# A change to a kernel

A Trainium2 kernel in Tile. Each change is traced through the code before it is run; then its result is given, and at the end why.

## The inputs

From the reference program:

~~~python
kernel_name = 'mk_sandwich_d1_jaxref_r8_a41854'
_drawn_inputs = setup_inputs
def setup_inputs(seed: int=0):
    np.random.seed(seed)
    _w = jnp.asarray
    def _L0_attn_setup():
        import jax, jax.numpy as jnp
        import numpy as np
        from jax import lax
        D_MODEL = 128
        STATE_DIM = 64
        BATCH = 4
        SEQ_LEN = 1024
        def _cayley_eigenvalues(a_params, n):
            half = n // 2
            a_full = jnp.zeros((n,), dtype=a_params.dtype)
            a_full = a_full.at[1:half + 1].set(a_params)
            a_full = a_full.at[half + 1:].set(-a_params[::-1][:n - half - 1])
            a_hat = jnp.fft.fft(a_full)
            omega = jnp.imag(a_hat)
            ones = jnp.ones_like(omega)
            num = lax.complex(ones, -omega)
            den = lax.complex(ones, omega)
            return num / den
        key = jax.random.key(seed)
        k1, k2, k3, k4 = jax.random.split(key, 4)
        u = jax.random.normal(k1, (BATCH, SEQ_LEN, D_MODEL), dtype=jnp.float32)
        a_params = jax.random.normal(k2, (STATE_DIM // 2,), dtype=jnp.float32) * 0.1
        B_w = jax.random.normal(k3, (STATE_DIM, D_MODEL), dtype=jnp.float32) / np.sqrt(D_MODEL)
        C_w = jax.random.normal(k4, (D_MODEL, STATE_DIM), dtype=jnp.float32) / np.sqrt(STATE_DIM)
        D = jnp.ones((D_MODEL,), dtype=jnp.float32)
        return {'u': u, 'a_params': a_params, 'B_w': B_w, 'C_w': C_w, 'D': D}
    _L0_attn_in = _L0_attn_setup()
    def _L0_ffn_setup():
        import jax, jax.numpy as jnp
        import numpy as np
        B, S, H = (2, 128, 128)
        E, F = (8, 512)
        GATE_TEMP = 0.1
        key = jax.random.key(seed)
        ks = jax.random.split(key, 6)
        s_h = 1.0 / np.sqrt(H)
        s_f = 1.0 / np.sqrt(F)
        return {'hidden_states': jax.random.normal(ks[0], (B, S, H), dtype=jnp.float32), 'w_router': jax.random.normal(ks[1], (H, E), dtype=jnp.float32) * s_h, 'w_gating': jax.random.normal(ks[2], (H, E), dtype=jnp.float32) * s_h, 'w_gate': jax.random.normal(ks[3], (E, H, F), dtype=jnp.float32) * s_h, 'w_up': jax.random.normal(ks[4], (E, H, F), dtype=jnp.float32) * s_h, 'w_down': jax.random.normal(ks[5], (E, F, H), dtype=jnp.float32) * s_f}
    _L0_ffn_in = _L0_ffn_setup()
    _d = {'L0_attn_u': _L0_attn_in['u'], 'L0_attn_a_params': _L0_attn_in['a_params'], 'L0_attn_B_w': _L0_attn_in['B_w'], 'L0_attn_C_w': _L0_attn_in['C_w'], 'L0_attn_D': _L0_attn_in['D'], 'L0_ffn_w_router': _L0_ffn_in['w_router'], 'L0_ffn_w_gating': _L0_ffn_in['w_gating'], 'L0_ffn_w_gate': _L0_ffn_in['w_gate'], 'L0_ffn_w_up': _L0_ffn_in['w_up'], 'L0_ffn_w_down': _L0_ffn_in['w_down']}
    _x0 = _d['L0_attn_u']
    _d['L0_attn_u'] = jax.random.normal(jax.random.fold_in(jax.random.key(seed), 1), (16, 512, 128), dtype=_x0.dtype)
    del _x0
    return _d
def setup_inputs(seed=0):
    import zlib
    import numpy as np
    out = dict(_drawn_inputs(seed))
    spreads = {'L0_attn_D': (1.0, 0.2)}
    factors = {}
    for name, (base, spread) in spreads.items():
        noise = np.random.default_rng([zlib.crc32(name.encode()), seed]).standard_normal(out[name].shape)
        drawn = base * np.exp(spread * noise) if base else spread * noise
        out[name] = jnp.asarray(drawn.astype(out[name].dtype))
    for name, factor in factors.items():
        out[name] = (out[name] * factor).astype(out[name].dtype)
    return out
~~~

## The kernel

This version passes the check below.

~~~python
import math
from contextlib import ExitStack
import numpy as np
import concourse.bass as bass
import concourse.tile as tile
from concourse import mybir
from concourse._compat import with_exitstack
from concourse.masks import make_identity
F32 = mybir.dt.float32
F32R = mybir.dt.float32r
AF = mybir.ActivationFunctionType
ALU = mybir.AluOpType
AX = mybir.AxisListType
PSUM = bass.MemoryType.PSUM
DRAM = bass.MemoryType.DRAM
P = 128
T = 512
NT = T // P
D = 128
N = 64
E = 8
F = 512
NF = F // P
LAG = 3
LN_EPS = 1e-5
def sine_table():
    m = np.arange(N // 2)[:, None]
    j = (np.arange(2 * N) % N)[None, :]
    def sine(k):
        return np.where(k % (N // 2) == 0, 0.0, np.sin(2.0 * np.pi * (k % N) / N))
    return np.ascontiguousarray(-(sine(j * (m + 1)) + sine(j * m)).astype(np.float32))
@with_exitstack
def sandwich(ctx, tc, x, a_params, B_w, C_w, Dv, w_router, w_gating, w_gate, w_up, w_down, sines, out):
    nc = tc.nc
    vec, act, pe, gp = nc.vector, nc.scalar, nc.tensor, nc.gpsimd
    NB = x.shape[0]
    pool = lambda name, bufs, **k: ctx.enter_context(tc.tile_pool(name=name, bufs=bufs, **k))
    const = pool("const", 1)
    fe = pool("fe", 1)
    small = pool("small", 3)
    hp = pool("h", 3)
    dram = pool("dram", 2, space=DRAM)
    ps_g = pool("ps_g", 2, space=PSUM)
    ps_u = pool("ps_u", 3, space=PSUM)
    ps_d = pool("ps_d", 2, space=PSUM)
    ps_f = pool("ps_f", 1, space=PSUM)
    ctx.enter_context(tc.manual_schedule())
    def on_pe(b):
        return b == 0 or b == NB - 1
    xts = {}
    def load_x(b):
        xts[b] = fe.tile([P, NT, D], F32, name=f"xt{b}", tag="xt", bufs=2)
        nc.sync.dma_start(out=xts[b], in_=x[b].rearrange("(c p) d -> p c d", p=P))
    raw = {}
    def load_w(e):
        if e < 3:
            gu = fe.tile([P, 2, T], F32, name=f"wgu{e}", tag="cwb", bufs=5)
            ts = [gu[:, 0], gu[:, 1]]
        else:
            ts = [fe.tile([P, F], F32, name=f"w{k}{e}", tag="raw", bufs=4) for k in "gu"]
        ts.append(fe.tile([P, F], F32, name=f"wd{e}", tag="raw", bufs=4))
        nc.sync.dma_start(out=ts[0], in_=w_gate[e])
        nc.sync.dma_start(out=ts[1], in_=w_up[e])
        nc.sync.dma_start(
            out=ts[2].rearrange("p (fc h) -> p fc h", fc=NF), in_=w_down[e].rearrange("(fc p) h -> p fc h", p=P)
        )
        raw[e] = ts
    W = {}
    def split_w(e, k, eng):
        src = raw[e][k]
        hi = const.tile([P, F], F32R, name=f"w{'gud'[k]}h{e}")
        lo = const.tile([P, F], F32R, name=f"w{'gud'[k]}l{e}")
        act.copy(hi, src)
        eng.tensor_tensor(lo, src, hi.bitcast(F32), ALU.subtract)
        W[k, e] = (hi, lo)
    st = const.tile([N // 2, P], F32, name="st")
    act.dma_start(out=st, in_=sines)
    av = const.tile([N // 2, 1], F32, name="av")
    act.dma_start(out=av, in_=a_params.unsqueeze(1))
    load_x(0)
    bw = const.tile([P, D], F32, name="bw")
    cw2 = const.tile([D, 2, N], F32, name="cw2")
    for i in range(2):
        act.dma_start(out=bw[N * i : N * i + N], in_=B_w)
        act.dma_start(out=cw2[:, i], in_=C_w)
    dbc = const.tile([P, D], F32, name="dbc")
    act.dma_start(out=dbc, in_=Dv.partition_broadcast(P))
    wrg = const.tile([D, 2, E], F32, name="wrg")
    act.dma_start(out=wrg[:, 0], in_=w_router)
    act.dma_start(out=wrg[:, 1], in_=w_gating)
    for e in range(3):
        load_w(e)
    ident = const.tile([P, P], F32, name="ident")
    make_identity(nc, ident)
    neghalf = const.tile([P, NT], F32, name="neghalf")
    gp.memset(neghalf, -0.5)
    zero = const.tile([P, 1], F32, name="zero")
    gp.memset(zero, 0.0)
    bases = const.tile([P, NT, 2, E], F32, name="bases")
    gp.memset(bases[:, :, 0], math.e)
    gp.memset(bases[:, :, 1], math.exp(10.0))
    cwp = []
    for i in range(2):
        t = const.tile([P, NT, 32], F32, name=f"cwp{i}")
        gp.memset(t, 0.0)
        cwp.append(t)
    tre = const.tile([P, T], F32, name="tre")
    tim = fe.tile([P, T], F32, name="tim", tag="oo")
    vec.memset(tre[:N, 0:1], 1.0)
    vec.memset(tre[N:, 0:1], 0.0)
    vec.memset(tim[:N, 0:1], 0.0)
    vec.memset(tim[N:, 0:1], -1.0)
    def rotations():
        tmps = fe.tile([P, T], F32, name="rtmp", tag="ob")
        tmp, tm2 = tmps[:, : T // 2], tmps[:, T // 2 :]
        om = ps_f.tile([P, 1], F32, name="om", tag="f")
        pe.matmul(om, st, av, start=True, stop=True)
        oms = small.tile([P, 1], F32, name="oms", bufs=1)
        vec.tensor_copy(oms, om)
        den = small.tile([P, 1], F32, name="den", bufs=1)
        vec.tensor_scalar(den, oms, oms, 1.0, ALU.mult, ALU.add)
        yield
        rd = small.tile([P, 1], F32, name="rd", bufs=1)
        vec.reciprocal(rd, den)
        yield
        z = small.tile([P, 2], F32, name="z0", tag="z", bufs=2)
        vec.tensor_scalar(z[:, 0:1], rd, 2.0, -1.0, ALU.mult, ALU.add)
        vec.scalar_tensor_tensor(z[:, 1:2], oms, -2.0, rd, ALU.mult, ALU.mult)
        yield
        w, k = 1, 0
        while w < T:
            zr, zi = z[:, 0:1], z[:, 1:2]
            last = 2 * w >= T
            if not last:
                sq = small.tile([P, 2], F32, name="sq", bufs=2)
                zn = small.tile([P, 2], F32, name="zn", tag="z", bufs=2)
                vec.tensor_tensor(sq, z, z, ALU.mult)
                vec.scalar_tensor_tensor(zn[:, 1:2], zr, 2.0, zi, ALU.mult, ALU.mult)
            vec.tensor_scalar(tmp[:, :w], tim[:, :w], zi, None, ALU.mult)
            if not last:
                vec.tensor_scalar(tm2[:, :w], tim[:, :w], zr, None, ALU.mult)
                vec.tensor_tensor(zn[:, 0:1], sq[:, 0:1], sq[:, 1:2], ALU.subtract)
            vec.scalar_tensor_tensor(tre[:, w : 2 * w], tre[:, :w], zr, tmp[:, :w], ALU.mult, ALU.subtract)
            yield
            if not last:
                vec.scalar_tensor_tensor(tim[:, w : 2 * w], tre[:, :w], zi, tm2[:, :w], ALU.mult, ALU.add)
                z = zn
                if k % 3 == 2:
                    sq = small.tile([P, 2], F32, name="sq", bufs=2)
                    m = small.tile([P, 1], F32, name="m", bufs=1)
                    vec.tensor_tensor(sq, z, z, ALU.mult)
                    vec.tensor_tensor(m, sq[:, 0:1], sq[:, 1:2], ALU.add)
                    vec.tensor_scalar(m, m, -0.5, 1.5, ALU.mult, ALU.add)
                    z = small.tile([P, 2], F32, name="z1", tag="z", bufs=2)
                    vec.tensor_scalar(z, zn, m, None, ALU.mult)
                yield
            w, k = 2 * w, k + 1
    bT = const.tile([D, P], F32, name="bT")
    cT = const.tile([P, D], F32, name="cT")
    def transposed_weights():
        pb = ps_f.tile([P, P], F32, name="pb", tag="f")
        pe.transpose(pb, bw, ident)
        act.copy(bT, pb)
        pc = ps_f.tile([P, P], F32, name="pc", tag="f")
        pe.transpose(pc, cw2.rearrange("d i n -> d (i n)"), ident)
        act.copy(cT, pc)
    def pause(k):
        for _ in range(k):
            yield
    def ln_stats(views):
        s6 = small.tile([P, NT, 6], F32, name="s6")
        for c in range(NT):
            vec.bn_stats(s6[:, c], views[c])
        return s6
    def ln_rstd(s6):
        mv = small.tile([P, NT, 2], F32, name="mv")
        for c in range(NT):
            vec.bn_aggr(mv[:, c], s6[:, c])
        ve = small.tile([P, NT], F32, name="ve")
        vec.tensor_scalar(ve, mv[:, :, 1], LN_EPS, None, ALU.add)
        rs = small.tile([P, NT], F32, name="rs")
        gp.tensor_tensor(rs, ve, neghalf, ALU.pow)
        return mv, rs
    def ln_norm(outs, views, mv, rs):
        for c in range(NT):
            vec.tensor_scalar(outs[c], views[c], mv[:, c, 0:1], rs[:, c : c + 1], ALU.subtract, ALU.mult)
    def tiles(t):
        return [t[:, c] for c in range(NT)]
    def features_write(src, name):
        blk = fe.tile([P, 4, NT, 32], F32, name=f"blk_{name}", tag="blk")
        vec.transpose(blk, src.rearrange("p c (j k) -> p j c k", j=4))
        scr = dram.tile([4, 32, 4, P], F32, name=f"scr_{name}", tag="scr", bufs=3)
        for q in range(4):
            nc.sync.dma_start(
                out=scr[:, :, q].rearrange("j k m -> k j m"),
                in_=blk[32 * q : 32 * q + 32].rearrange("p j c k -> p j (c k)"),
            )
        return scr
    def features_read(scr, name):
        t = fe.tile([D, T], F32, name=f"ft_{name}", tag="ft")
        nc.sync.dma_start(out=t, in_=scr.rearrange("j k q m -> (j k) (q m)"))
        return t
    def features_pe(src, name):
        ps = ps_f.tile([D, T], F32, name=f"fp_{name}", tag="f")
        for c in range(NT):
            pe.transpose(ps[:, P * c : P * c + P], src[:, c], ident)
        return ps
    def features(src, name, direct):
        if direct:
            ps = features_pe(src, name)
            yield
            t = fe.tile([D, T], F32, name=f"ft_{name}", tag="ft")
            act.copy(t, ps)
            yield
            return t
        scr = features_write(src, name)
        t = features_read(scr, name)
        yield from pause(4)
        return t
    blocks = {}
    def front(b):
        xt = xts[b]
        if 0 < b < NB - 1:
            load_x(b + 1)
        s6 = ln_stats(tiles(xt))
        yield
        mv, rs = ln_rstd(s6)
        yield from pause(1 if b == 0 else 2)
        u = fe.tile([P, NT, D], F32, name=f"u{b}", tag="u")
        ln_norm(tiles(u), tiles(xt), mv, rs)
        yield
        du = fe.tile([P, NT, D], F32, name=f"du{b}", tag="du")
        gp.tensor_tensor(du, u, dbc.unsqueeze(1).broadcast_to([P, NT, D]), ALU.mult)
        uT = yield from features(u, f"u{b}", on_pe(b))
        bu = ps_f.tile([P, T], F32, name=f"bu{b}", tag="f")
        pe.matmul(bu, bT, uT, start=True, stop=True)
        yield
        v = fe.tile([P, T], F32, name=f"v{b}", tag="v")
        if on_pe(b):
            vec.tensor_tensor(v, bu, tre, ALU.mult)
        else:
            tv = "p (c q i) -> p c q i"
            vec.tensor_tensor(
                v.rearrange(tv, q=4, i=32),
                bu.rearrange("p (q c i) -> p c q i", q=4, i=32),
                tre.rearrange(tv, q=4, i=32),
                ALU.mult,
            )
        yield
        vec.tensor_tensor_scan(v, v, zero.broadcast_to([P, T]), 0.0, ALU.add, ALU.add)
        yield
        (vec if b == 0 else gp).tensor_tensor(v, v, tre, ALU.mult)
        yield from pause(1 if b == 0 else 2)
        yp = ps_f.tile([P, NT, D], F32, name=f"yp{b}", tag="f")
        for c in range(NT):
            pe.matmul(yp[:, c], v[:, P * c : P * c + P], cT, start=True, stop=True)
        yield
        vec.tensor_tensor(du, yp, du, ALU.add)
        yield
        s6 = ln_stats(tiles(du))
        yield
        mv, rs = ln_rstd(s6)
        yield from pause(1 if b == 0 else 2)
        ln_norm(tiles(du), tiles(du), mv, rs)
        yield
        x2 = fe.tile([P, NT, D], F32, name=f"x2{b}", tag="x2", bufs=3)
        (vec if b == 0 else gp).tensor_tensor(x2, xt, du, ALU.add)
        yield from pause(1 if b == 0 else 2)
        s6 = ln_stats(tiles(x2))
        yield
        mv, rs = ln_rstd(s6)
        yield from pause(1 if b == 0 else 2)
        xn = fe.tile([P, NT, D], F32, name=f"xn{b}", tag="u")
        ln_norm(tiles(xn), tiles(x2), mv, rs)
        yield
        xT = yield from features(xn, f"x{b}", on_pe(b))
        xh = fe.tile([D, T], F32R, name=f"xh{b}", tag="xh", bufs=2)
        act.copy(xh, xT)
        yield
        xl = fe.tile([D, T], F32R, name=f"xl{b}", tag="xl", bufs=2)
        vec.tensor_tensor(xl, xT, xh.bitcast(F32), ALU.subtract)
        blocks[b] = dict(xh=xh, xl=xl, x2=x2, xT=xT)
    def route(b):
        G2 = NT * 2
        xT = blocks[b]["xT"]
        lg = ps_f.tile([P, G2, E], F32, name=f"lg{b}", tag="f")
        for c in range(NT):
            pe.matmul(
                lg[:, 2 * c : 2 * c + 2], xT[:, P * c : P * c + P], wrg.rearrange("d g e -> d (g e)"),
                start=True, stop=True,
            )
        yield
        bc = lambda t, n: t.unsqueeze(2).broadcast_to([P, n, E])
        mx = small.tile([P, G2], F32, name="mx", bufs=2)
        vec.tensor_reduce(mx, lg, AX.X, ALU.max)
        ez = small.tile([P, G2, E], F32, name="ez", bufs=2)
        vec.tensor_tensor(ez, lg, bc(mx, G2), ALU.subtract)
        if b == 0:
            e4 = ez.rearrange("p (c g) e -> p c g e", g=2)
            act.activation(e4[:, :, 0], e4[:, :, 0], AF.Exp)
            act.activation(e4[:, :, 1], e4[:, :, 1], AF.Exp, scale=10.0)
            yield
        else:
            for i in range(G2):
                gp.tensor_tensor(ez[:, i], bases.rearrange("p c g e -> p (c g) e")[:, i], ez[:, i], ALU.pow)
                yield from pause(2)
        sm = small.tile([P, G2], F32, name="sm", bufs=2)
        vec.tensor_reduce(sm, ez, AX.X, ALU.add)
        vec.reciprocal(sm, sm)
        vec.tensor_tensor(ez, ez, bc(sm, G2), ALU.mult)
        yield
        pr = ez.rearrange("p (c g) e -> p c g e", g=2)
        cw0 = small.tile([P, NT, E], F32, name="cw0", bufs=2)
        vec.tensor_tensor(cw0, pr[:, :, 0], pr[:, :, 1], ALU.mult)
        cs = small.tile([P, NT], F32, name="cs", bufs=2)
        vec.tensor_reduce(cs, cw0, AX.X, ALU.add)
        vec.tensor_scalar(cs, cs, 1e-9, None, ALU.add)
        vec.reciprocal(cs, cs)
        yield
        cwt = cwp[b % 2]
        vec.tensor_tensor(cwt[:, :, 0:E], cw0, bc(cs, NT), ALU.mult)
        cwT = small.tile([P, NT, 32], F32, name="cwT", bufs=2)
        vec.transpose(cwT, cwt)
        scw = dram.tile([E, 4, P], F32, name=f"scw{b}", tag="scw")
        for c in range(4):
            nc.sync.dma_start(
                out=scw.rearrange("e q (c i) -> e q c i", i=32)[:, :, c], in_=cwT[32 * c : 32 * c + E]
            )
        cwb = []
        for i in range(4):
            t = fe.tile([P, 2, T], F32, name=f"cwb{b}_{i}", tag="cwb", bufs=5)
            nc.sync.dma_start(
                out=t, in_=scw[2 * i : 2 * i + 2].rearrange("e q m -> e (q m)").partition_broadcast(P)
            )
            cwb.append(t)
        blocks[b]["cwb"] = cwb
    def back(b, acc):
        x2 = blocks[b]["x2"]
        yield
        ob = fe.tile([P, 4, NT, 32], F32, name=f"ob{b}", tag="ob")
        order = "p (c q i) -> p q c i" if on_pe(b) else "p (q c i) -> p q c i"
        vec.transpose(ob, acc.rearrange(order, q=4, c=NT))
        scr = dram.tile([4, 32, 4, P], F32, name=f"sco{b}", tag="sco")
        for j in range(4):
            nc.sync.dma_start(
                out=scr[:, :, j].rearrange("q i m -> i q m"),
                in_=ob[32 * j : 32 * j + 32].rearrange("p q c k -> p q (c k)"),
            )
        ot = fe.tile([P, 4, NT, 32], F32, name=f"ot{b}", tag="ot")
        nc.sync.dma_start(out=ot.rearrange("p j c k -> p (j c k)"), in_=scr.rearrange("q i j m -> (q i) (j m)"))
        yield from pause(7)
        views = [ot[:, :, c] for c in range(NT)]
        s6 = ln_stats(views)
        yield
        mv, rs = ln_rstd(s6)
        yield
        ln_norm(views, views, mv, rs)
        yield
        oo = fe.tile([P, NT, D], F32, name=f"oo{b}", tag="oo")
        jk = lambda t: t.rearrange("p c (j k) -> p c j k", j=4)
        gp.tensor_tensor(jk(oo), jk(x2), ot.rearrange("p j c k -> p c j k"), ALU.add)
        nc.sync.dma_start(out=out[b].rearrange("(c p) d -> p c d", p=P), in_=oo)
    def finish(b, acc, ps, cw):
        x2 = blocks[b]["x2"]
        tp = ps_f.tile([P, NT, D], F32, name="tp", tag="f")
        t = hp.tile([P, T], F32, name="ctl", tag="ct", bufs=2)
        oo = fe.tile([P, NT, D], F32, name=f"oo{b}", tag="oo")
        s6 = small.tile([P, NT, 6], F32, name="s6")
        mv = small.tile([P, NT, 2], F32, name="mv")
        rs = small.tile([P, NT], F32, name="rs")
        for c in range(NT):
            k = slice(P * c, P * c + P)
            vec.tensor_tensor(t[:, k], ps[:, k], cw[:, k], ALU.mult)
            vec.tensor_tensor(acc[:, k], acc[:, k], t[:, k], ALU.add)
            pe.transpose(tp[:, c], acc[:, k], ident)
        for c in range(NT):
            vec.bn_stats(s6[:, c], tp[:, c])
            vec.bn_aggr(mv[:, c], s6[:, c])
            vec.tensor_scalar(mv[:, c, 1:2], mv[:, c, 1:2], LN_EPS, None, ALU.add)
            gp.tensor_tensor(rs[:, c : c + 1], mv[:, c, 1:2], neghalf[:, 0:1], ALU.pow)
        for c in range(NT):
            vec.tensor_scalar(oo[:, c], tp[:, c], mv[:, c, 0:1], rs[:, c : c + 1], ALU.subtract, ALU.mult)
            vec.tensor_tensor(oo[:, c], oo[:, c], x2[:, c], ALU.add)
            (nc.sync if c % 2 else nc.scalar).dma_start(out=out[b, P * c : P * c + P], in_=oo[:, c])
    def mm3(ps, w, cs, mh, ml, first, last):
        pe.matmul(ps, w[0][:, cs], mh, start=first, stop=False)
        pe.matmul(ps, w[1][:, cs], mh, start=False, stop=False)
        pe.matmul(ps, w[0][:, cs], ml, start=False, stop=last)
    pend = {}
    accs = {}
    dps = {}
    def up(n):
        b, e, fc = n // 32, n // 4 % 8, n % 4
        B = blocks[b]
        cs = slice(128 * fc, 128 * fc + 128)
        g = ps_g.tile([P, T], F32, name=f"g{n}", tag="g")
        mm3(g, W[0, e], cs, B["xh"], B["xl"], True, True)
        u = ps_u.tile([P, T], F32, name=f"uu{n}", tag="u")
        mm3(u, W[1, e], cs, B["xh"], B["xl"], True, True)
        s = hp.tile([P, T], F32, name=f"sg{n}", tag="sg", bufs=2)
        act.activation(s, g, AF.Silu)
        pend[n] = s, u
    def on_pool(n):
        return n % 2 == 0 and n >= 32
    def gate(n):
        s, u = pend[n]
        if on_pool(n):
            h = hp.tile([P, T], F32, name=f"hh{n}", tag="hh", bufs=2)
        else:
            h = u
        vec.tensor_tensor(h, s, u, ALU.mult)
        pend[n] = h
    def split_hi(n):
        hi = hp.tile([P, T], F32R, name=f"hi{n}", tag="hi", bufs=LAG + 1)
        act.copy(hi, pend[n])
        pend[n] = pend[n], hi
    def split_lo(n):
        h, hi = pend[n]
        lo = hp.tile([P, T], F32R, name=f"lo{n}", tag="lo", bufs=LAG + 1)
        (gp if on_pool(n) else vec).tensor_tensor(lo, h, hi.bitcast(F32), ALU.subtract)
        pend[n] = hi, lo
    def down(n):
        b, e, fc = n // 32, n // 4 % 8, n % 4
        if fc == 0:
            dps[b, e] = ps_d.tile([P, T], F32, name=f"d{n}", tag="d")
        cs = slice(128 * fc, 128 * fc + 128)
        mm3(dps[b, e], W[2, e], cs, *pend.pop(n), fc == 0, fc == NF - 1)
    def combine(b, e):
        ps = dps.pop((b, e))
        cw = blocks[b]["cwb"][e // 2][:, e % 2]
        if e == 0:
            accs[b] = fe.tile([P, T], F32, name=f"acc{b}", tag="acc")
            vec.tensor_tensor(accs[b], ps, cw, ALU.mult)
        elif b == NB - 1 and e == E - 1:
            finish(b, accs.pop(b), ps, cw)
        else:
            t = hp.tile([P, T], F32, name=f"ct{b}_{e}", tag="ct", bufs=2)
            vec.tensor_tensor(t, ps, cw, ALU.mult)
            gp.tensor_tensor(accs[b], accs[b], t, ALU.add)
    def chain(b):
        yield from front(b)
        yield
        yield from route(b)
    def drive(g):
        return next(g, 1) is not None
    transposed_weights()
    rot = rotations()
    f = front(0)
    splits = [(e, k) for e in range(3) for k in range(3)]
    i = 0
    while not drive(f):
        i += 1
        for _ in range(4):
            drive(rot)
        if i in (4, 6) or i >= 8:
            if splits:
                split_w(*splits.pop(0), gp)
    for _ in rot:
        pass
    for s in splits:
        split_w(*s, gp)
    if NB > 1:
        load_x(1)
    load_w(3)
    total = NB * 32
    side = [route(0)]
    LEAD = 45
    for n in range(total + LAG):
        b, s = divmod(n, 32)
        if 0 <= n - 1 < total:
            split_hi(n - 1)
        if n < total:
            up(n)
        if n == 0:
            for i in range(1, min(NB, 3)):
                if 32 * i <= LEAD:
                    side.append(chain(i))
            first = side[1]
        elif (n + LEAD) % 32 == 0 and (n + LEAD) // 32 < NB:
            side.append(chain((n + LEAD) // 32))
        m = n - LAG
        if 0 <= m < total:
            down(m)
        m = n - (LAG if n == total + LAG - 1 else LAG + 2)
        if m >= 0 and m % 4 == 3:
            combine(m // 32, m // 4 % 8)
            if m % 32 == 31 and m // 32 in accs:
                side.append(back(m // 32, accs.pop(m // 32)))
        if n < total:
            for g in list(side):
                if drive(g) or g is first and n % 2 == 0 and drive(g):
                    side.remove(g)
        if 0 <= n - 1 < total:
            split_lo(n - 1)
        if n < total:
            gate(n)
        if b == 0 and n < total:
            e = n // 4 + 3
            if e < E and n % 4 < 3:
                split_w(e, n % 4, gp)
            elif n % 4 == 3 and e + 1 < E:
                load_w(e + 1)
_INS = [
    "L0_attn_u", "L0_attn_a_params", "L0_attn_B_w", "L0_attn_C_w", "L0_attn_D",
    "L0_ffn_w_router", "L0_ffn_w_gating", "L0_ffn_w_gate", "L0_ffn_w_up", "L0_ffn_w_down",
]
def kernel(**inputs):
    import concourse.bacc as _bacc
    from concourse.bass_utils import run_bass_kernel_spmd as _run
    nc = _bacc.Bacc("TRN2", target_bir_lowering=False, num_devices=1)
    arrays, args = {}, []
    for name in _INS + ["sines"]:
        a = np.ascontiguousarray(inputs[name]) if name in inputs else sine_table()
        arrays[f"in_{name}_dram"] = a
        args.append(
            nc.dram_tensor(f"in_{name}_dram", a.shape, mybir.dt.from_np(a.dtype), kind="ExternalInput").ap()
        )
    shape = tuple(inputs["L0_attn_u"].shape)
    args.append(nc.dram_tensor("out_0_dram", shape, F32, kind="ExternalOutput").ap())
    with tile.TileContext(nc) as tc:
        sandwich(tc, *args)
    r = _run(nc, [arrays], core_ids=[0])
    return r.results[0]["out_0_dram"]
~~~

## The check

Each version is built for the chip and then run in the instruction-level simulator with its race detector on. The run must end, and the outputs must be finite and agree with the reference within bounds. A version can fail by a data race, a semaphore race, a deadlock, NaN or inf, wrong values, a read of memory that it has not written, or a refusal by the build. The simulator fills memory that was never written with NaN and refuses most reads of bytes that still belong to an earlier tile. Tile gives a tile its slot at its first write; tiles of one tag take their slots in the order in which the code first writes them, while other ready work may be reordered; a deadlock over slots is found when the kernel is built.

## Change 1, to the kernel above

~~~diff
--- before.py
+++ after.py
@@ -47,6 +47,7 @@
     ctx.enter_context(tc.manual_schedule())
     def on_pe(b):
         return b == 0 or b == NB - 1
+    fe.tile([P, 512], F32, name='dummy', tag='dummy')
     xts = {}
     def load_x(b):
         xts[b] = fe.tile([P, NT, D], F32, name=f"xt{b}", tag="xt", bufs=2)
@@ -155,24 +156,26 @@
                     vec.tensor_scalar(z, zn, m, None, ALU.mult)
                 yield
             w, k = 2 * w, k + 1
-    bT = const.tile([D, P], F32, name="bT")
+    bT = [const.tile([D, P], F32R, name=f"bT{i}") for i in range(2)]
     cT = const.tile([P, D], F32, name="cT")
     def transposed_weights():
         pb = ps_f.tile([P, P], F32, name="pb", tag="f")
         pe.transpose(pb, bw, ident)
-        act.copy(bT, pb)
+        act.copy(bT[0], pb)
+        vec.tensor_tensor(bT[1], pb, bT[0].bitcast(F32), ALU.subtract)
         pc = ps_f.tile([P, P], F32, name="pc", tag="f")
         pe.transpose(pc, cw2.rearrange("d i n -> d (i n)"), ident)
         act.copy(cT, pc)
     def pause(k):
         for _ in range(k):
             yield
-    def ln_stats(views):
+    def ln_coef(views, gap):
         s6 = small.tile([P, NT, 6], F32, name="s6")
         for c in range(NT):
             vec.bn_stats(s6[:, c], views[c])
-        return s6
-    def ln_rstd(s6):
+            if c == 1 and gap:
+                yield
+        yield
         mv = small.tile([P, NT, 2], F32, name="mv")
         for c in range(NT):
             vec.bn_aggr(mv[:, c], s6[:, c])
@@ -180,10 +183,18 @@
         vec.tensor_scalar(ve, mv[:, :, 1], LN_EPS, None, ALU.add)
         rs = small.tile([P, NT], F32, name="rs")
         gp.tensor_tensor(rs, ve, neghalf, ALU.pow)
-        return mv, rs
-    def ln_norm(outs, views, mv, rs):
-        for c in range(NT):
-            vec.tensor_scalar(outs[c], views[c], mv[:, c, 0:1], rs[:, c : c + 1], ALU.subtract, ALU.mult)
+        yield from pause(1 + gap)
+        nm = small.tile([P, NT], F32, name="nm")
+        vec.scalar_tensor_tensor(nm, mv[:, :, 0], -1.0, rs, ALU.mult, ALU.mult)
+        return rs, nm
+    def ln_norm(outs, views, rs, nm):
+        for c in range(NT):
+            act.activation(outs[c], views[c], AF.Identity, scale=rs[:, c : c + 1], bias=nm[:, c : c + 1])
+    def ln_add(outs, views, adds, rs, nm):
+        for c in range(NT):
+            act.activation(adds[c], adds[c], AF.Identity, bias=nm[:, c : c + 1])
+        for c in range(NT):
+            vec.scalar_tensor_tensor(outs[c], views[c], rs[:, c : c + 1], adds[c], ALU.mult, ALU.add)
     def tiles(t):
         return [t[:, c] for c in range(NT)]
     def features_write(src, name):
@@ -217,23 +228,32 @@
         t = features_read(scr, name)
         yield from pause(4)
         return t
+    def mm3(ps, w, cs, mh, ml, first, last):
+        pe.matmul(ps, w[0][:, cs], mh, start=first, stop=False)
+        pe.matmul(ps, w[1][:, cs], mh, start=False, stop=False)
+        pe.matmul(ps, w[0][:, cs], ml, start=False, stop=last)
     blocks = {}
     def front(b):
+        gap = 0 if b == 0 else 1
+        eng = gp if gap else vec
         xt = xts[b]
         if 0 < b < NB - 1:
             load_x(b + 1)
-        s6 = ln_stats(tiles(xt))
-        yield
-        mv, rs = ln_rstd(s6)
-        yield from pause(1 if b == 0 else 2)
+        rs, nm = yield from ln_coef(tiles(xt), gap)
         u = fe.tile([P, NT, D], F32, name=f"u{b}", tag="u")
-        ln_norm(tiles(u), tiles(xt), mv, rs)
+        ln_norm(tiles(u), tiles(xt), rs, nm)
         yield
         du = fe.tile([P, NT, D], F32, name=f"du{b}", tag="du")
         gp.tensor_tensor(du, u, dbc.unsqueeze(1).broadcast_to([P, NT, D]), ALU.mult)
         uT = yield from features(u, f"u{b}", on_pe(b))
+        uh = fe.tile([D, T], F32R, name=f"uh{b}", tag="uh")
+        act.copy(uh, uT)
+        yield
+        ul = fe.tile([D, T], F32R, name=f"ul{b}", tag="ul")
+        eng.tensor_tensor(ul, uT, uh.bitcast(F32), ALU.subtract)
+        yield from pause(2 * gap)
         bu = ps_f.tile([P, T], F32, name=f"bu{b}", tag="f")
-        pe.matmul(bu, bT, uT, start=True, stop=True)
+        mm3(bu, bT, slice(0, P), uh, ul, True, True)
         yield
         v = fe.tile([P, T], F32, name=f"v{b}", tag="v")
         if on_pe(b):
@@ -249,29 +269,21 @@
         yield
         vec.tensor_tensor_scan(v, v, zero.broadcast_to([P, T]), 0.0, ALU.add, ALU.add)
         yield
-        (vec if b == 0 else gp).tensor_tensor(v, v, tre, ALU.mult)
-        yield from pause(1 if b == 0 else 2)
+        eng.tensor_tensor(v, v, tre, ALU.mult)
+        yield from pause(1 + gap)
         yp = ps_f.tile([P, NT, D], F32, name=f"yp{b}", tag="f")
         for c in range(NT):
             pe.matmul(yp[:, c], v[:, P * c : P * c + P], cT, start=True, stop=True)
         yield
         vec.tensor_tensor(du, yp, du, ALU.add)
         yield
-        s6 = ln_stats(tiles(du))
-        yield
-        mv, rs = ln_rstd(s6)
-        yield from pause(1 if b == 0 else 2)
-        ln_norm(tiles(du), tiles(du), mv, rs)
-        yield
+        rs, nm = yield from ln_coef(tiles(du), gap)
         x2 = fe.tile([P, NT, D], F32, name=f"x2{b}", tag="x2", bufs=3)
-        (vec if b == 0 else gp).tensor_tensor(x2, xt, du, ALU.add)
-        yield from pause(1 if b == 0 else 2)
-        s6 = ln_stats(tiles(x2))
-        yield
-        mv, rs = ln_rstd(s6)
-        yield from pause(1 if b == 0 else 2)
+        ln_add(tiles(x2), tiles(du), tiles(xt), rs, nm)
+        yield
+        rs, nm = yield from ln_coef(tiles(x2), gap)
         xn = fe.tile([P, NT, D], F32, name=f"xn{b}", tag="u")
-        ln_norm(tiles(xn), tiles(x2), mv, rs)
+        ln_norm(tiles(xn), tiles(x2), rs, nm)
         yield
         xT = yield from features(xn, f"x{b}", on_pe(b))
         xh = fe.tile([D, T], F32R, name=f"xh{b}", tag="xh", bufs=2)
@@ -350,15 +362,10 @@
         nc.sync.dma_start(out=ot.rearrange("p j c k -> p (j c k)"), in_=scr.rearrange("q i j m -> (q i) (j m)"))
         yield from pause(7)
         views = [ot[:, :, c] for c in range(NT)]
-        s6 = ln_stats(views)
-        yield
-        mv, rs = ln_rstd(s6)
-        yield
-        ln_norm(views, views, mv, rs)
-        yield
+        rs, nm = yield from ln_coef(views, 1)
         oo = fe.tile([P, NT, D], F32, name=f"oo{b}", tag="oo")
-        jk = lambda t: t.rearrange("p c (j k) -> p c j k", j=4)
-        gp.tensor_tensor(jk(oo), jk(x2), ot.rearrange("p j c k -> p c j k"), ALU.add)
+        jk = lambda t: [t[:, c].rearrange("p (j k) -> p j k", j=4) for c in range(NT)]
+        ln_add(jk(oo), views, jk(x2), rs, nm)
         nc.sync.dma_start(out=out[b].rearrange("(c p) d -> p c d", p=P), in_=oo)
     def finish(b, acc, ps, cw):
         x2 = blocks[b]["x2"]
@@ -382,10 +389,6 @@
             vec.tensor_scalar(oo[:, c], tp[:, c], mv[:, c, 0:1], rs[:, c : c + 1], ALU.subtract, ALU.mult)
             vec.tensor_tensor(oo[:, c], oo[:, c], x2[:, c], ALU.add)
             (nc.sync if c % 2 else nc.scalar).dma_start(out=out[b, P * c : P * c + P], in_=oo[:, c])
-    def mm3(ps, w, cs, mh, ml, first, last):
-        pe.matmul(ps, w[0][:, cs], mh, start=first, stop=False)
-        pe.matmul(ps, w[1][:, cs], mh, start=False, stop=False)
-        pe.matmul(ps, w[0][:, cs], ml, start=False, stop=last)
     pend = {}
     accs = {}
     dps = {}
@@ -464,7 +467,7 @@
     load_w(3)
     total = NB * 32
     side = [route(0)]
-    LEAD = 45
+    LEAD = 52
     for n in range(total + LAG):
         b, s = divmod(n, 32)
         if 0 <= n - 1 < total:
~~~

### Trace

1. Hunks in order.
- `fe.tile([P, 512], F32, name='dummy', tag='dummy')`: a new `fe` tag of 2048 bytes, never named again.
- `bT` becomes two F32R tiles. `bT[1]` is made by `vec` from PSUM `pb` and `bT[0]`.
- `ln_stats`/`ln_rstd` merge into the generator `ln_coef`, with a new `small` tag `nm`. `ln_norm` moves to `act`. `ln_add` is new and overwrites its `adds`.
- `mm3` moves up. `front` gains `uh`, `ul` and a three-pass `bu`. Residuals go through `ln_add`, and yields change.
- `back` uses `ln_coef(views, 1)` and `ln_add`.
- `LEAD` goes from 45 to 52.

2. Does SBUF still fit? Old bytes per partition:
- `const`: 98304 for the split weights plus 7072 for the rest = 105376.
- `fe`: xt 4096, cwb 20480, raw 8192, seven single tags (oo, ob, blk, ft, u, du, v) 14336, x2 6144, xh and xl 8192, acc and ot 4096 = 65536.
- `hp`: ct, sg, hh 12288, hi and lo 16384 = 28672.
- `small`: 2816.

The sum is 202400. Added: dummy 2048, bT 512, uh 2048, ul 2048, nm 96 = 6752, giving 209152. The Trainium skill's SBUF page puts the usable size near 208 KiB, or 212992 bytes. About 3840 bytes remain, with the dummy counted in full. PSUM is unchanged at 2+3+2+1 = 8 banks.

3. The dummy has no writer and no reader. No access can reach unwritten bytes through it, and a slot is given only at a first write.

4. Operand legality.
- `vec.tensor_tensor(bT[1], pb, bT[0].bitcast(F32), ...)` has one PSUM input, which the skill's PSUM page permits.
- `eng.tensor_tensor(ul, uT, uh.bitcast(F32), ...)` on `gp` reads only SBUF, because `features` returns an SBUF tile on both paths.
- `act.activation(..., AF.Identity, scale=rs[:, c:c+1], bias=nm[:, c:c+1])` uses [P,1] pointers.
- In `back`, `views`, `jk(x2)` and `jk(oo)` are each [P,4,32] per c, so shapes agree.
- `mm3(bu, bT, slice(0, P), uh, ul, True, True)`: F32R on both sides, start on the first pass only, stop on the third.

5. Arithmetic. `nm = -mean*rs`. `ln_norm` gives x*rs+nm. `ln_add` gives views*rs + (adds − mean*rs), the normalised value plus the residual. Overwriting `xt` is harmless only if nobody reads it afterwards: its readers are the first LN and this add. `x2` in `back` was already read for `xn` long before. The values hold.

6. Is `tre` written, in program order, before block 0 reads it? `rotations` finishes its `tre` writes by drive 20. `front(0)` with gap 0: drive 3 makes u, 4 transposes, 5 copies ft, 6 makes uh, 7 makes ul and bu, 8 makes v. Before drive 8, i=7 and 28 rotation drives have been made.

7. Drive numbers for gap 1, not direct:
- 1: load_x and stats; 5: u; 6: du, blk, ft; 10: uh; 11: ul; 13: bu; 14: v; 18: yp; 19: du.
- 20–24: LN2 and ln_add; 25–29: LN3 and xn; 30: blk, ft; 34: xh; 35: xl and `blocks[b]`.
- 36: lg; 37: its reads; 55: cwb.

Chain 1 starts at n=0 with two drives on even n. `blocks[1]` exists at n=22 (needed at 32) and cwb at n=36 (needed at `combine(1,0)`, n=40). Chain b≥2 starts at n=32b−52: `blocks[b]` at 32b−18, cwb at 32b+2, needed at 32b+8. No KeyError.

8. Steady slots: chain b+1's drive is chain b's minus 32.
- ft: lg at 36, next write at 38. u: last read 30, next write 37. xt: last read 24, next load 33. blk: 30 against 38.
- ps_f: lg 36–37, next bu at 45.
- x2: `back(b-3)` ends at n=32b−48, and x2(b) comes at 32b−29.
- xh(b) at 32b−19, after `up` of block b−2 ended at 32b−33.
- cwb: the fourth tile of b needs the third of b−1, free after n=32b−4.

All clear.

9. Chains 1 and 2 are not in that rhythm, so they need a separate look. Chain 2 starts at n=12, when chain 1 is at drives 19 and 20. Its `load_x(3)` takes the slot of xt1, whose last readers (`ln_add`, chain 1 drive 24) are written at n=15. Can the sync DMA wait on something that needs sync behind it? The n=15 work needs yp1, du1 and LN2, with no later DMA. Weights split at n=12–14 (e=6) were loaded at n=11, ahead in the queue. `load_w(7)` at n=15 queues behind xt3, but its first `act.copy` is at n=16, after the `ln_add` instructions on ACT. No cycle.

10. u: u2 is written at n=16 and read at n=17; xn1 is written at n=18. Clean.

ft, with one buffer, is sharper. `ft_u2` is written at n=17 and read by uh2 at n=21 and ul2 at n=22. Chain 1's drive 30 falls at n=19 and writes `ft_x1`, ahead of those readers. So that DMA waits for uh2 (ACT) and ul2 (Pool). What could block these?
- `act.copy(xh1, ft_x1)` is written at n=22, after uh2 at n=21 on the ACT queue.
- xl1 waits on VectorE before ul2 is written, but ul2 is on `gp` and needs only uh2 and ft_u2.
- Pool work ahead of ul2, such as the n=20 combine add, depends on vec, PE and ACT work from earlier n.
- The DMA filling ft_u2 precedes ft_x1 on sync, and no weight load follows n=15.

The wait chain is ft_x1 → ul2 → uh2 → ft_u2, and it ends. It needs the three queues to be independent, which the skill's overview states, and a builder that lets other ready work proceed.

11. Other single buffers there. blk_u2 (n=17) drains through sync DMAs ahead of blk_x1 (n=19). du1 ends at n=15, du2 begins at n=17. ps_f: lg1 is written at n=23 and read at n=24 before bu2, since chain 1 stands first in `side`.

12. `small` with three buffers: LN windows last five drives, with at most two chains and one `back` alive. mv and rs last until nm and the apply, and no fourth tile begins inside an older window. Block 15, direct: fp_u15 comes at chain 14's drive 38, after lg.

13. Weighing. No fault is established. The riskiest access is `ft_x1` written at n=19 before the readers of `ft_u2`; `eng.tensor_tensor(ul, uT, ...)` on Pool closes it, as nothing ahead of it waits for `ft_x1`. The residual risks are a slot deadlock at build there or at xt3, then space. The forecast is a pass.

Verdict before the run: it passes the check (chance of passing: 72 in 100).

### Result

The version passed the check.

## Why change 1 passed

A near version deadlocked:

~~~text
DeadlockException: Deadlock detected!
Tile xt3_709 (needed by I-710, InstDMACopy from kernel.py::53) is waiting for a slot of tag 'xt' of pool 'fe' (bufs=2); all of that tag's slots are held by xt1_388, xt2_411.
Tile g15_855 (needed by I-856, InstMatmult from kernel.py::231) is waiting for a slot of tag 'g' of pool 'ps_g' (bufs=2); all of that tag's slots are held by g13_793, g14_817.
If the tiles on a line above must be live at the same time, raise bufs= for their tag or give some of them another tag.
  line 522, in kernel: with tile.TileContext(nc) as tc:
~~~

From that version to this one:

~~~diff
--- before.py
+++ after.py
@@ -48,4 +48,5 @@
     def on_pe(b):
         return b == 0 or b == NB - 1
+    fe.tile([P, 512], F32, name='dummy', tag='dummy')
     xts = {}
     def load_x(b):
@@ -467,5 +468,5 @@
     total = NB * 32
     side = [route(0)]
-    LEAD = 54
+    LEAD = 52
     for n in range(total + LAG):
         b, s = divmod(n, 32)
~~~

The place most likely to break was the load of `xt3`. Chain 2 issues `load_x(3)` on its first drive, and `xt3` needs the slot of `xt1`, whose last readers are the `vec.scalar_tensor_tensor` lines of chain 1's `ln_add`, which wait for its `act.activation` lines on ACT, at drive 24, n = 15.

With `LEAD = 54` chain 2 starts at n = 10. `load_w(6)`, issued at n = 11, then stands behind `xt3` on the sync queue. The `act.copy(hi, src)` of the splits at n = 12 to 14 waits for those weights, and `ln_add` at n = 15 stands behind it on ACT. The cycle is closed: `xt3`, weights, copy, `ln_add`, `xt1`.

The message names `xt3` waiting on slots held by `xt1` and `xt2`, and `g15` waiting on `g13` and `g14`. The Silu that would free `g13` is behind the stuck copy on ACT. The message does not name the copy, so that link is likely, read from the code.

`LEAD = 52` starts chain 2 at n = 12, after `load_w(6)`. `load_w(7)` at n = 15 does follow `xt3`, but its first copy is at n = 16, behind `ln_add`. The rule comes from the code's queue order, which `tc.manual_schedule()` pins, and the message: with the order pinned so, no load may stand behind a slot wait whose release follows that load's own reader. In the earlier kernel `LEAD = 45` started chain 2 at n = 19, after the last weight load.

On a chip. No chip run of this version is shown, and a pass in the simulator leaves that open.

The trace in hindsight. The forecast was right. Step 9 decided it: it placed `load_x(3)` at n = 12, found the weights for n = 12 to 14 "loaded at n=11, ahead in the queue", and set `load_w(7)`'s first copy after `ln_add`. The near version shows that this order is what matters.

The recounted space total (209152), the drive numbers and the slot windows all stand.

Step 13 ranked `ft_x1` above `xt3`; the near version's deadlock names `xt3`. Step 10 leaned partly on a builder that "lets other ready work proceed". The pass settles its doubt and the doubt about space, for the build only.

To carry over. Under `tc.manual_schedule()`, when a change moves the start of a software-pipelined chain, list the loads queued on the same DMA queue after its first slot-waiting load, and check that no consumer of theirs stands, on an in-order engine, ahead of the instruction that frees that slot.
